# A change to a kernel

A Trainium2 kernel in raw Bass. Each change is traced through the code before it is run; then its result is given, and at the end why.

## The inputs

From the reference program:

~~~python
kernel_name = 'mk_dlrm_tower_d1_rec_r8_270b8a'
~~~

The reference program's inputs, by name, type and shape:

~~~text
dense_ctx: float32 [2048, 16]
ids: int32 [2048, 27]
tbl_0: float32 [12500, 128]
tbl_1: float32 [1250, 128]
tbl_2: float32 [1250, 128]
tbl_3: float32 [125000, 128]
tbl_4: float32 [1250, 128]
tbl_5: float32 [1000, 128]
tbl_6: float32 [12500, 128]
tbl_7: float32 [1250, 128]
tbl_8: float32 [1250, 128]
tbl_9: float32 [12500, 128]
tbl_10: float32 [1250, 128]
tbl_11: float32 [1000, 128]
tbl_12: float32 [12500, 128]
tbl_13: float32 [12500, 128]
tbl_14: float32 [1250, 128]
tbl_15: float32 [1000, 128]
tbl_16: float32 [12500, 128]
tbl_17: float32 [1000, 128]
tbl_18: float32 [1000, 128]
tbl_19: float32 [12500, 128]
tbl_20: float32 [1250, 128]
tbl_21: float32 [12500, 128]
tbl_22: float32 [1250, 128]
tbl_23: float32 [1250, 128]
tbl_24: float32 [1000, 128]
tbl_25: float32 [1000, 128]
tbl_26: float32 [1000, 128]
W_top1: float32 [367, 512]
b_top1: float32 [512]
W_top2: float32 [512, 256]
b_top2: float32 [256]
W_top3: float32 [256, 1]
~~~

## The kernel

This version passes the check below.

~~~python
import numpy as np
SAMPLES, DIM, FEATURES, DENSE = 2048, 128, 27, 16
TILE = 128
TILES = SAMPLES // TILE
UNIT_TILES = 2
UNIT = UNIT_TILES * TILE
UNITS = SAMPLES // UNIT
GROUPS, GROUP = 4, 32
HALF = GROUP // 2
PICKED_ROWS = {5: 1000, 11: 1000, 15: 1000, 17: 1000, 18: 1000, 24: 1000, 25: 1000, 26: 1000, 1: 1250, 2: 1250}
PICKED = list(PICKED_ROWS)
GATHERED = [f for f in range(FEATURES) if f not in PICKED]
NP, NG = len(PICKED), len(GATHERED)
ORDER = GATHERED + PICKED
CHUNKS = [-(-PICKED_ROWS[f] // 128) for f in PICKED]
FIRST = [sum(CHUNKS[:k]) for k in range(NP)]
ALL = sum(CHUNKS)
BUNCHES = 2
BUNCH = max(CHUNKS) // BUNCHES
PER_TILE = NP * BUNCHES // UNIT_TILES
EARLY = NP // 2 * BUNCHES
BEFORE_DOTS = 4
RING = 3
ID_SLOTS = 4
RAW = 4
SHIFTS = (FEATURES - 1) // 2
WRAPPED = FEATURES + SHIFTS
PARTS = 3
ANCHORS = FEATURES // PARTS
PAIRS = ANCHORS * SHIFTS
DENSE_IN = [11, 5, 0]
PART_ROWS = [PAIRS + d for d in DENSE_IN]
H1, H2 = 512, 256
H1C, H2C = H1 // 128, H2 // 128
MLP = H1C + H2C + 1
PER_BANK = 4
BANKFULS = [GATHERED[a:a + PER_BANK] for a in range(0, NG, PER_BANK)]
NB = len(BANKFULS)
TRIPS = [(2 * u, 2 * u + 2) for u in range(UNITS - 1)] + [(TILES - 2, TILES - 1), (TILES - 1, TILES)]
WHOLE = UNITS - 1
ZT_TILES = 4
def first_layer_rows():
    rows = []
    dense = FEATURES * (FEATURES - 1) // 2
    for part in range(PARTS):
        for i in range(part * ANCHORS, (part + 1) * ANCHORS):
            for k in range(1, SHIFTS + 1):
                a, b = sorted((ORDER[i], ORDER[(i + k) % FEATURES]))
                rows.append(b * (b - 1) // 2 + a)
        rows += range(dense, dense + DENSE_IN[part])
        dense += DENSE_IN[part]
        rows += [-1] * (128 - PART_ROWS[part])
    return np.array(rows)
def row_numbers():
    return np.concatenate([n * np.arange(128)[:, None] + np.arange(n)[None, :] for n in CHUNKS], axis=1)
def build(nc, ids, picked_ids, tables, picked_tables, denseT, w1, b1, w2, b2, w3, ident_in, row_of_in, zeros_in, out):
    from contextlib import ExitStack
    import concourse.bass as bass
    from concourse import mybir
    from concourse.alu_op_type import AluOpType as ALU
    F32, F32R, I32, U32 = mybir.dt.float32, mybir.dt.float32r, mybir.dt.int32, mybir.dt.uint32
    ACT = mybir.ActivationFunctionType
    ctx = ExitStack()
    with ctx:
        def sb(name, shape, dt=F32):
            return ctx.enter_context(nc.sbuf_tensor(name, shape, dt))
        def pb(name, banks=1):
            return ctx.enter_context(nc.psum_tensor(name, [128, 512] if banks == 1 else [128, banks, 512], F32))
        def sem(name):
            return ctx.enter_context(nc.semaphore(name))
        ident = sb("ident", [128, 128])
        row_of = sb("row_of", [128, ALL])
        index = sb("index", [128, TILES, FEATURES], I32)
        ids_of = sb("ids_of", [128, ID_SLOTS, UNIT], I32)
        rows = sb("rows", [128, 2, NG, DIM])
        hi = sb("hi", [128, ALL * DIM], F32R)
        lo = sb("lo", [128, ALL * DIM], F32R)
        onehot = sb("onehot", [128, RING, BUNCH, UNIT], F32R)
        pickedT = sb("pickedT", [128, 2, NP, UNIT])
        eT = sb("eT", [128, 2, TILE, FEATURES])
        pairs = sb("pairs", [128, WRAPPED, GROUP])
        packed = sb("packed", [128, FEATURES, SHIFTS])
        zT = sb("zT", [128, PARTS, ZT_TILES * TILE])
        w1s = sb("w1s", [128, PARTS, H1])
        w2s = sb("w2s", [128, H1C, H2])
        w3s = sb("w3s", [128, H2C])
        b1s = sb("b1s", [128, H1C])
        b2s = sb("b2s", [128, H2C])
        h1 = sb("h1", [128, H1C, UNIT])
        h2 = sb("h2", [128, H2C, UNIT])
        ys = sb("ys", [1, 2, UNIT])
        turned = [pb(f"turned{k}") for k in range(2)]
        dots = pb("dots", 2)
        pick = [pb(f"pick{k}") for k in range(2)]
        layer = pb("layer")
        zturn = pb("zturn")
        index_loaded = [sem("index_loaded_first"), sem("index_loaded_rest")]
        gathered = [[sem(f"gathered{k}_{j}") for j in range(NB)] for k in range(2)]
        ident_loaded, row_of_loaded = sem("ident_loaded"), sem("row_of_loaded")
        weights_loaded = sem("weights_loaded")
        table_loaded = [sem(f"table_loaded{k}") for k in range(NP)]
        ids_loaded = [sem(f"ids_loaded{k}") for k in range(ID_SLOTS)]
        hi_split, lo_split = sem("hi_split"), sem("lo_split")
        dots_cleared = sem("dots_cleared")
        turned_filled, turned_copied = sem("turned_filled"), sem("turned_copied")
        onehot_ready, onehot_used = sem("onehot_ready"), sem("onehot_used")
        pick_copied, picked_placed = sem("pick_copied"), sem("picked_placed")
        dots_filled, dots_regrouped = sem("dots_filled"), sem("dots_regrouped")
        pairs_packed = sem("pairs_packed")
        zturn_filled, zT_copied = sem("zturn_filled"), sem("zT_copied")
        dense_loaded = [sem(f"dense_loaded{k}") for k in range(2)]
        layer_filled, layer_copied = sem("layer_filled"), sem("layer_copied")
        y_stored, table_in = [sem(f"y_stored{k}") for k in range(2)], sem("table_in")
        raw_halves = [pickedT[:, 1, :, :].rearrange("p f b -> p (f b)"), eT[:, 1, :, :].rearrange("p b f -> p (b f)")]
        def raw_of(k):
            half, at = raw_halves[k % RAW // 2], k % 2 * max(CHUNKS) * DIM
            return half[:, at:at + CHUNKS[k] * DIM]
        def chunks_of(k):
            return slice(FIRST[k] * DIM, (FIRST[k] + CHUNKS[k]) * DIM)
        def bunch(i):
            u, k, part = i // (NP * BUNCHES), i // BUNCHES % NP, i % BUNCHES
            n = CHUNKS[k] // BUNCHES
            return u, k, range(FIRST[k] + part * n, FIRST[k] + (part + 1) * n)
        def trip_of_unit(u):
            return u if u < WHOLE else len(TRIPS) - 1
        def zT_columns(trip):
            t0, t1 = TRIPS[trip]
            return slice(t0 % ZT_TILES * TILE, (t0 % ZT_TILES + t1 - t0) * TILE)
        def layer_place(trip, m):
            t0, t1 = TRIPS[trip]
            bank = layer if trip < WHOLE else [layer, pick[0], pick[1]][(MLP * (trip - WHOLE) + m) % 3]
            return bank, (t1 - t0) * TILE
        BUNCHES_IN_ALL = UNITS * NP * BUNCHES
        block = ctx.enter_context(nc.Block())
        @block.gpsimd
        def _(pool):
            for n in range(TILES):
                if n < 2:
                    pool.wait_ge(index_loaded[n], 16)
                for a, f in enumerate(GATHERED):
                    if n >= 2 and a % PER_BANK == 0:
                        pool.wait_ge(turned_filled, NB * (n - 2) + a // PER_BANK + 1)
                    pool.indirect_dma_start(
                        rows[:, n % 2, a, :], None, tables[f],
                        bass.IndirectOffsetOnAxis(ap=index[:, n, f:f + 1].bitcast(U32), axis=0),
                    ).then_inc(gathered[n % 2][a // PER_BANK], 16)
        @block.sync
        def _(sp):
            by_tile = ids.rearrange("(n p) f -> p n f", p=TILE)
            def load_ids(i):
                u, k = i // NP, i % NP
                if i >= ID_SLOTS:
                    sp.wait_ge(onehot_ready, BUNCHES * (i - ID_SLOTS + 1))
                sp.dma_start(ids_of[:, i % ID_SLOTS, :],
                             picked_ids[k:k + 1, u * UNIT:(u + 1) * UNIT].partition_broadcast(128)
                             .rearrange("p o b -> p (o b)")).then_inc(ids_loaded[i % ID_SLOTS], 16)
            def load_dense(u):
                if u >= 2:
                    sp.wait_ge(layer_filled, MLP * (u - 2) + H1C)
                at = 0
                for part, d in enumerate(DENSE_IN):
                    if d:
                        sp.dma_start(zT[PAIRS:PAIRS + d, part, u % 2 * UNIT:(u % 2 + 1) * UNIT],
                                     denseT[at:at + d, u * UNIT:(u + 1) * UNIT]).then_inc(dense_loaded[u % 2], 16)
                        at += d
            def store_y(trip):
                t0, t1 = TRIPS[trip]
                sp.wait_ge(layer_copied, MLP * (trip + 1))
                sp.dma_start(out[t0 * TILE:t1 * TILE, :].rearrange("b o -> o b"),
                             ys[:, trip % 2, 0:(t1 - t0) * TILE]).then_inc(y_stored[trip % 2], 16)
            sp.dma_start(index[:, 0, :], by_tile[:, 0, :]).then_inc(index_loaded[0], 16)
            load_ids(0)
            sp.dma_start(raw_of(0), picked_tables[0]).then_inc(table_loaded[0], 16)
            sp.dma_start(index[:, 1:TILES, :], by_tile[:, 1:TILES, :]).then_inc(index_loaded[1], 16)
            for k in range(1, NP):
                if k < ID_SLOTS:
                    load_ids(k)
                elif k - 1 >= ID_SLOTS:
                    load_ids(k - 1)
                if k >= RAW:
                    sp.wait_ge(lo_split, k - RAW + 1)
                sp.dma_start(raw_of(k), picked_tables[k]).then_inc(table_loaded[k], 16)
            load_ids(NP - 1)
            sp.dma_start(w1s[:, :, :], w1.rearrange("(a r) n -> r a n", a=PARTS)).then_inc(weights_loaded, 16)
            sp.dma_start(w2s[:, :, :], w2.rearrange("(c p) n -> p c n", p=128)).then_inc(weights_loaded, 16)
            sp.dma_start(w3s[:, :], w3).then_inc(weights_loaded, 16)
            sp.dma_start(b1s[:, :], b1).then_inc(weights_loaded, 16)
            sp.dma_start(b2s[:, :], b2).then_inc(weights_loaded, 16)
            for part in range(1, PARTS):
                r = PART_ROWS[part]
                sp.dma_start(zT[r:128, part, :], zeros_in[0:128 - r, :]).then_inc(weights_loaded, 16)
            load_dense(0)
            load_dense(1)
            for u in range(1, UNITS):
                for k in range(NP):
                    load_ids(u * NP + k)
                    if k == NP // 2:
                        if u >= 2:
                            load_dense(u)
                        if u >= 3:
                            store_y(u - 3)
            for trip in range(UNITS - 3, len(TRIPS)):
                store_y(trip)
            for k in range(2):
                sp.wait_ge(y_stored[k], 16 * len(range(k, len(TRIPS), 2)))
        @block.scalar
        def _(act):
            act.dma_start(row_of[:, :], row_of_in).then_inc(row_of_loaded, 16)
            act.dma_start(ident[:, :], ident_in).then_inc(ident_loaded, 16)
            def split_high(k):
                act.wait_ge(table_loaded[k], 16)
                nc.scalar.copy(hi[:, chunks_of(k)], raw_of(k)).then_inc(hi_split, 1)
            def copy_turned(n, j):
                if j == 0 and n >= 2:
                    act.wait_ge(dots_filled, 2 * (n - 1))
                if j == 0 and n == 1:
                    act.wait_ge(lo_split, NP)
                act.wait_ge(turned_filled, NB * n + j + 1)
                a, fs = j * PER_BANK, len(BANKFULS[j])
                nc.scalar.copy(eT[:, n % 2, :, a:a + fs],
                               turned[(NB * n + j) % 2][:, 0:fs * TILE].rearrange("p (f b) -> p b f", f=fs))\
                  .then_inc(turned_copied, 1)
            picks_seen = [0]
            def copy_picks(count):
                for i in range(picks_seen[0], picks_seen[0] + count):
                    u, k, _ = bunch(i)
                    if i % BUNCHES == BUNCHES - 1:
                        if u >= 2 and k == 0:
                            act.wait_ge(picked_placed, UNIT_TILES * (u - 1))
                        act.wait_ge(onehot_used, i + 1)
                        nc.scalar.copy(pickedT[:, u % 2, k, :], pick[(u * NP + k) % 2][:, 0:UNIT])\
                          .then_inc(pick_copied, 1)
                picks_seen[0] += count
            def place_picked(n):
                u, t = n // UNIT_TILES, n % UNIT_TILES
                if n >= 2:
                    act.wait_ge(dots_filled, 2 * (n - 1))
                act.wait_ge(pick_copied, NP * (u + 1))
                nc.scalar.copy(eT[:, n % 2, :, NG:FEATURES],
                               pickedT[:, u % 2, :, t * TILE:(t + 1) * TILE].rearrange("p f b -> p b f"))\
                  .then_inc(picked_placed, 1)
            def pack(n):
                act.wait_ge(dots_regrouped, n + 1)
                if n >= 1:
                    act.wait_ge(zturn_filled, n)
                flat = pairs[:, :, :].rearrange("p j i -> p (j i)")
                by_anchor = bass.AP(flat.tensor, flat.offset + GROUP,
                                    [list(flat.ap[0]), [GROUP + 1, FEATURES], [GROUP, SHIFTS]])
                nc.scalar.copy(packed[:, :, :], by_anchor).then_inc(pairs_packed, 1)
            def copy_zT(n):
                act.wait_ge(zturn_filled, n + 1)
                if n >= ZT_TILES:
                    act.wait_ge(layer_filled, MLP * (n // UNIT_TILES - 2) + H1C)
                at = n % ZT_TILES * TILE
                nc.scalar.copy(zT[0:PAIRS, :, at:at + TILE],
                               zturn[0:PAIRS, 0:PARTS * TILE].rearrange("p (a b) -> p a b", a=PARTS))\
                  .then_inc(zT_copied, 1)
            def copy_layer(trip, m):
                act.wait_ge(layer_filled, MLP * trip + m + 1)
                bank, n = layer_place(trip, m)
                if m < H1C:
                    op = nc.scalar.activation(h1[:, m, 0:n], bank[:, 0:n], ACT.Relu, bias=b1s[:, m:m + 1])
                elif m < H1C + H2C:
                    op = nc.scalar.activation(h2[:, m - H1C, 0:n], bank[:, 0:n], ACT.Relu,
                                              bias=b2s[:, m - H1C:m - H1C + 1])
                else:
                    if trip >= 2:
                        act.wait_ge(y_stored[trip % 2], 16 * (trip // 2))
                    op = nc.scalar.copy(ys[:, trip % 2, 0:n], bank[0:1, 0:n])
                op.then_inc(layer_copied, 1)
            act.wait_ge(dots_cleared, 1)
            nc.scalar.copy(ys[:, 0, 0:1], dots[0:1, 0, 0:1]).then_inc(table_in, 1)
            for k in range(NP // 2):
                split_high(k)
                if k > 0:
                    copy_picks(BUNCHES)
            copy_picks(BUNCHES)
            split_high(NP // 2)
            split_high(NP // 2 + 1)
            for n in range(TILES - 1):
                u = n // 2 - 1
                copy_turned(n, 0)
                copy_picks(2)
                if n % 2 == 1 and u >= 0:
                    copy_layer(u, 1)
                elif u >= 1:
                    copy_layer(u - 1, 5)
                copy_turned(n, 1)
                if n == 0:
                    split_high(NP // 2 + 2)
                copy_picks(2)
                if n % 2 == 1 and u >= 0:
                    copy_layer(u, 2)
                elif u >= 1:
                    copy_layer(u - 1, 6)
                copy_turned(n, 2)
                if n == 0:
                    split_high(NP // 2 + 3)
                copy_picks(2)
                if n % 2 == 1 and u >= 0:
                    copy_layer(u, 3)
                copy_turned(n, 3)
                if n == 0:
                    split_high(NP // 2 + 4)
                else:
                    pack(n - 1)
                copy_picks(2)
                if n == 0:
                    act.wait_ge(weights_loaded, 16 * (PARTS + 4))
                else:
                    copy_zT(n - 1)
                if n % 2 == 1:
                    place_picked(n)
                    if u >= 0:
                        copy_layer(u, 4)
                copy_turned(n, 4)
                copy_picks(2)
                if n % 2 == 0:
                    place_picked(n)
                    if u >= 0:
                        copy_layer(u, 0)
            n, u = TILES - 1, WHOLE - 1
            copy_turned(n, 0)
            copy_layer(u, 1)
            copy_layer(u, 2)
            place_picked(n)
            copy_layer(u, 3)
            copy_layer(u, 4)
            copy_turned(n, 1)
            pack(n - 1)
            copy_zT(n - 1)
            for m in range(5, MLP):
                copy_layer(u, m)
            for m in range(H1C):
                copy_layer(WHOLE, m)
            copy_turned(n, 2)
            for m in range(H1C, MLP):
                copy_layer(WHOLE, m)
            copy_turned(n, 3)
            copy_turned(n, 4)
            pack(n)
            copy_zT(n)
            for m in range(MLP):
                copy_layer(WHOLE + 1, m)
        @block.vector
        def _(dve):
            nc.vector.memset(dots[:, :, :], 0.0).then_inc(dots_cleared, 1)
            dve.wait_ge(row_of_loaded, 16)
            def one_hots(i):
                u, k, chunks = bunch(i)
                n = len(chunks)
                at = u * NP + k
                if i % BUNCHES == 0:
                    dve.wait_ge(ids_loaded[at % ID_SLOTS], 16 * (at // ID_SLOTS + 1))
                if i >= RING:
                    dve.wait_ge(onehot_used, i - RING + 1)
                nc.vector.tensor_tensor(
                    onehot[:, i % RING, 0:n, :],
                    ids_of[:, at % ID_SLOTS, :].unsqueeze(1).to_broadcast([128, n, UNIT]),
                    row_of[:, chunks.start:chunks.stop].unsqueeze(2).to_broadcast([128, n, UNIT]),
                    ALU.is_equal).then_inc(onehot_ready, 1)
            def split_low(k):
                dve.wait_ge(hi_split, k + 1)
                part = chunks_of(k)
                nc.vector.tensor_tensor(lo[:, part], raw_of(k), hi[:, part].bitcast(F32),
                                        ALU.subtract).then_inc(lo_split, 1)
            def regroup(n):
                dve.wait_ge(dots_filled, 2 * (n + 1))
                if n >= 1:
                    dve.wait_ge(pairs_packed, n)
                by_pair = dots[:, :, 0:HALF * FEATURES].rearrange("p h (q j) -> p j h q", q=HALF)
                nc.vector.transpose(pairs[:, 0:FEATURES, :].rearrange("p j (h q) -> p j h q", h=2), by_pair)
                nc.vector.transpose(pairs[:, FEATURES:WRAPPED, :].rearrange("p j (h q) -> p j h q", h=2),
                                    by_pair[:, 0:SHIFTS, :, :]).then_inc(dots_regrouped, 1)
            for k in range(NP):
                for part in range(BUNCHES):
                    one_hots(k * BUNCHES + part)
                split_low(k)
            at = NP * BUNCHES
            for n in range(TILES):
                upto = min(EARLY + PER_TILE * (n + 1) + BEFORE_DOTS + RING - 1, BUNCHES_IN_ALL)
                while at < upto:
                    one_hots(at)
                    at += 1
                regroup(n)
        @block.tensor
        def _(pe):
            def turn_rows(n, j):
                pe.wait_ge(gathered[n % 2][j], 16 * len(BANKFULS[j]) * (n // 2 + 1))
                if NB * n + j >= 2:
                    pe.wait_ge(turned_copied, NB * n + j - 1)
                for c in range(len(BANKFULS[j])):
                    op = nc.tensor.transpose(turned[(NB * n + j) % 2][:, c * TILE:(c + 1) * TILE],
                                             rows[:, n % 2, j * PER_BANK + c, :], ident[:, :])
                op.then_inc(turned_filled, 1)
            picks_done = [0]
            def picks(count):
                for i in range(picks_done[0], picks_done[0] + count):
                    u, k, chunks = bunch(i)
                    at = u * NP + k
                    bank = pick[at % 2]
                    if i % BUNCHES == 0 and at >= 2:
                        pe.wait_ge(pick_copied, at - 1)
                    if u == 0 and i % BUNCHES == 0:
                        pe.wait_ge(lo_split, k + 1)
                    pe.wait_ge(onehot_ready, i + 1)
                    for c, chunk in enumerate(chunks):
                        part = slice(chunk * DIM, (chunk + 1) * DIM)
                        first = chunk == FIRST[k]
                        last = chunk == FIRST[k] + CHUNKS[k] - 1
                        nc.tensor.matmul(bank[:, 0:UNIT], hi[:, part], onehot[:, i % RING, c, :], start=first, stop=False)
                        op = nc.tensor.matmul(bank[:, 0:UNIT], lo[:, part], onehot[:, i % RING, c, :], start=False, stop=last)
                    op.then_inc(onehot_used, 1)
                picks_done[0] += count
            def dot_products(n, h):
                if h == 0:
                    pe.wait_ge(turned_copied, NB * (n + 1))
                    pe.wait_ge(picked_placed, n + 1)
                    if n == 0:
                        pe.wait_ge(dots_cleared, 1)
                    else:
                        pe.wait_ge(dots_regrouped, n)
                for q in range(HALF):
                    for g in range(GROUPS):
                        b = g * GROUP + h * HALF + q
                        op = nc.tensor.matmul(dots[g * 32:g * 32 + FEATURES, h, q * FEATURES:(q + 1) * FEATURES],
                                              eT[:, n % 2, b, :], eT[:, n % 2, b, :], start=True, stop=True,
                                              tile_position=(0, 32 * g))
                op.then_inc(dots_filled, 1)
            def turn_pairs(n):
                pe.wait_ge(pairs_packed, n + 1)
                if n >= 1:
                    pe.wait_ge(zT_copied, n)
                for part in range(PARTS):
                    src = packed[:, part * ANCHORS:(part + 1) * ANCHORS, :].rearrange("p i k -> p (i k)")
                    op = nc.tensor.transpose(zturn[0:PAIRS, part * TILE:(part + 1) * TILE], src, ident[:, :])
                op.then_inc(zturn_filled, 1)
            def dense_layer(trip, m):
                t0, t1 = TRIPS[trip]
                if m == 0:
                    pe.wait_ge(zT_copied, t1)
                    pe.wait_ge(dense_loaded[min(trip, WHOLE) % 2], 32 * (min(trip, WHOLE) // 2 + 1))
                bank, n = layer_place(trip, m)
                result = MLP * trip + m
                if trip < WHOLE:
                    if result > 0:
                        pe.wait_ge(layer_copied, result)
                else:
                    before = 0 if m < H1C else H1C if m < H1C + H2C else H1C + H2C
                    pe.wait_ge(layer_copied, max(MLP * trip + before, result - 2, MLP * WHOLE))
                    if result == MLP * WHOLE:
                        pe.wait_ge(pick_copied, UNITS * NP)
                cols = zT_columns(trip)
                if m < H1C:
                    terms = [(w1s[:, p, m * 128:(m + 1) * 128], zT[:, p, cols]) for p in range(PARTS)]
                elif m < H1C + H2C:
                    a = (m - H1C) * 128
                    terms = [(w2s[:, c, a:a + 128], h1[:, c, 0:n]) for c in range(H1C)]
                else:
                    terms = [(w3s[:, c:c + 1], h2[:, c, 0:n]) for c in range(H2C)]
                to = bank[0:128 if m < MLP - 1 else 1, 0:n]
                for i, (w, x) in enumerate(terms):
                    op = nc.tensor.matmul(to, w, x, start=i == 0, stop=i == len(terms) - 1)
                op.then_inc(layer_filled, 1)
            picks(EARLY)
            pe.wait_ge(ident_loaded, 16)
            for n in range(TILES - 1):
                u = n // 2 - 1
                turn_rows(n, 0)
                picks(2)
                if n % 2 == 1 and u >= 0:
                    dense_layer(u, 1)
                elif u >= 1:
                    dense_layer(u - 1, 5)
                turn_rows(n, 1)
                if n >= 1:
                    dot_products(n - 1, 0)
                picks(2)
                if n % 2 == 1 and u >= 0:
                    dense_layer(u, 2)
                elif u >= 1:
                    dense_layer(u - 1, 6)
                turn_rows(n, 2)
                if n >= 1:
                    dot_products(n - 1, 1)
                picks(2)
                if n % 2 == 1 and u >= 0:
                    dense_layer(u, 3)
                turn_rows(n, 3)
                picks(2)
                if n == 0:
                    pe.wait_ge(weights_loaded, 16 * (PARTS + 4))
                else:
                    turn_pairs(n - 1)
                if n % 2 == 1 and u >= 0:
                    dense_layer(u, 4)
                turn_rows(n, 4)
                picks(2)
                if n % 2 == 0 and u >= 0:
                    dense_layer(u, 0)
            n, u = TILES - 1, WHOLE - 1
            turn_rows(n, 0)
            dense_layer(u, 1)
            dense_layer(u, 2)
            dot_products(n - 1, 0)
            dot_products(n - 1, 1)
            dense_layer(u, 3)
            dense_layer(u, 4)
            turn_rows(n, 1)
            turn_pairs(n - 1)
            for m in range(5, MLP):
                dense_layer(u, m)
            for m in range(H1C):
                dense_layer(WHOLE, m)
            turn_rows(n, 2)
            for m in range(H1C, MLP):
                dense_layer(WHOLE, m)
            turn_rows(n, 3)
            turn_rows(n, 4)
            dot_products(n, 0)
            dot_products(n, 1)
            turn_pairs(n)
            for m in range(MLP):
                dense_layer(WHOLE + 1, m)
def kernel(**inputs):
    import concourse.bacc as bacc
    from concourse import mybir
    from concourse.bass_utils import run_bass_kernel_spmd
    nc = bacc.Bacc("TRN2", target_bir_lowering=False, num_devices=1)
    ids = np.ascontiguousarray(inputs["ids"])
    w1 = np.asarray(inputs["W_top1"])
    w1 = np.concatenate([w1, np.zeros((1, H1), w1.dtype)])
    arrays = {
        "ids": ids,
        "picked_ids": np.ascontiguousarray(ids.T[PICKED]),
        "denseT": np.ascontiguousarray(np.asarray(inputs["dense_ctx"]).T),
        "w1": np.ascontiguousarray(w1[first_layer_rows()]),
        "b1": np.ascontiguousarray(np.asarray(inputs["b_top1"]).reshape(H1C, 128).T),
        "w2": np.ascontiguousarray(inputs["W_top2"]),
        "b2": np.ascontiguousarray(np.asarray(inputs["b_top2"]).reshape(H2C, 128).T),
        "w3": np.ascontiguousarray(np.asarray(inputs["W_top3"]).reshape(H2C, 128).T),
        "ident_in": np.eye(128, dtype=np.float32),
        "row_of_in": row_numbers().astype(np.float32),
        "zeros_in": np.zeros((128 - PAIRS, ZT_TILES * TILE), np.float32),
    }
    for f in GATHERED:
        arrays[f"tbl_{f}"] = np.ascontiguousarray(inputs[f"tbl_{f}"])
    for f, n in zip(PICKED, CHUNKS):
        padded = np.zeros((128 * n, DIM), np.float32)
        padded[:PICKED_ROWS[f]] = np.asarray(inputs[f"tbl_{f}"])
        arrays[f"picked_{f}"] = padded.reshape(128, n * DIM)
    aps = {n: nc.dram_tensor(f"in_{n}", a.shape, mybir.dt.from_np(a.dtype), kind="ExternalInput").ap()
           for n, a in arrays.items()}
    tables = {f: aps.pop(f"tbl_{f}") for f in GATHERED}
    picked_tables = [aps.pop(f"picked_{f}") for f in PICKED]
    out = nc.dram_tensor("out_y", [SAMPLES, 1], mybir.dt.float32, kind="ExternalOutput").ap()
    build(nc, tables=tables, picked_tables=picked_tables, out=out, **aps)
    result = run_bass_kernel_spmd(nc, [{f"in_{n}": a for n, a in arrays.items()}], core_ids=[0])
    return result.results[0]["out_y"]
~~~

## The check

Each version is built for the chip and then run in the instruction-level simulator with its race detector on. The run must end, and the outputs must be finite and agree with the reference within bounds. A version can fail by a data race, a semaphore race, a deadlock, NaN or inf, wrong values, a read of memory that it has not written, or a refusal by the build. The simulator fills memory that was never written with NaN and refuses most reads of bytes that still belong to an earlier tile.

## Change 1, to the kernel above

~~~diff
--- before.py
+++ after.py
@@ -9,20 +9,29 @@
 HALF = GROUP // 2
 PICKED_ROWS = {5: 1000, 11: 1000, 15: 1000, 17: 1000, 18: 1000, 24: 1000, 25: 1000, 26: 1000, 1: 1250, 2: 1250}
 PICKED = list(PICKED_ROWS)
+LAST_IN = range(UNITS)
 GATHERED = [f for f in range(FEATURES) if f not in PICKED]
 NP, NG = len(PICKED), len(GATHERED)
-ORDER = GATHERED + PICKED
+ORDER = GATHERED + PICKED[::-1]
 CHUNKS = [-(-PICKED_ROWS[f] // 128) for f in PICKED]
 FIRST = [sum(CHUNKS[:k]) for k in range(NP)]
 ALL = sum(CHUNKS)
+PICKS = [(u, k) for u in range(UNITS) for k in range(NP) if k < NP - 1 or u in LAST_IN]
 BUNCHES = 2
 BUNCH = max(CHUNKS) // BUNCHES
-PER_TILE = NP * BUNCHES // UNIT_TILES
-EARLY = NP // 2 * BUNCHES
-BEFORE_DOTS = 4
+BUNCHES_IN_ALL = BUNCHES * len(PICKS)
+FIRST_PICK = [sum(1 for v, _ in PICKS if v < u) for u in range(UNITS + 1)]
 RING = 3
 ID_SLOTS = 4
 RAW = 4
+TURN_EARLY = 6
+def bunches_in(n):
+    u = n // UNIT_TILES + 1
+    if u >= UNITS:
+        return (0,) * 5
+    both = BUNCHES * (FIRST_PICK[u + 1] - FIRST_PICK[u])
+    mine = both // 2 if n % UNIT_TILES else both - both // 2
+    return tuple((mine + 4 - j) // 5 for j in range(5))
 SHIFTS = (FEATURES - 1) // 2
 WRAPPED = FEATURES + SHIFTS
 PARTS = 3
@@ -34,8 +43,13 @@
 H1C, H2C = H1 // 128, H2 // 128
 MLP = H1C + H2C + 1
 PER_BANK = 4
-BANKFULS = [GATHERED[a:a + PER_BANK] for a in range(0, NG, PER_BANK)]
-NB = len(BANKFULS)
+NB = -(-(NG + 1) // PER_BANK)
+def gathered_in(n):
+    return GATHERED if n // UNIT_TILES in LAST_IN else GATHERED + PICKED[-1:]
+def bank_of(n, j):
+    return j * PER_BANK, min(PER_BANK, len(gathered_in(n)) - j * PER_BANK)
+def gathers_until(n, j):
+    return sum(bank_of(m, j)[1] for m in range(n % 2, n + 1, 2))
 TRIPS = [(2 * u, 2 * u + 2) for u in range(UNITS - 1)] + [(TILES - 2, TILES - 1), (TILES - 1, TILES)]
 WHOLE = UNITS - 1
 ZT_TILES = 4
@@ -72,7 +86,7 @@
         row_of = sb("row_of", [128, ALL])
         index = sb("index", [128, TILES, FEATURES], I32)
         ids_of = sb("ids_of", [128, ID_SLOTS, UNIT], I32)
-        rows = sb("rows", [128, 2, NG, DIM])
+        rows = sb("rows", [128, 2, NG + 1, DIM])
         hi = sb("hi", [128, ALL * DIM], F32R)
         lo = sb("lo", [128, ALL * DIM], F32R)
         onehot = sb("onehot", [128, RING, BUNCH, UNIT], F32R)
@@ -93,10 +107,10 @@
         dots = pb("dots", 2)
         pick = [pb(f"pick{k}") for k in range(2)]
         layer = pb("layer")
-        zturn = pb("zturn")
+        numbers = pb("numbers")
         index_loaded = [sem("index_loaded_first"), sem("index_loaded_rest")]
         gathered = [[sem(f"gathered{k}_{j}") for j in range(NB)] for k in range(2)]
-        ident_loaded, row_of_loaded = sem("ident_loaded"), sem("row_of_loaded")
+        ident_loaded, row_of_loaded, numbers_ready = sem("ident_loaded"), sem("row_of_loaded"), sem("numbers_ready")
         weights_loaded = sem("weights_loaded")
         table_loaded = [sem(f"table_loaded{k}") for k in range(NP)]
         ids_loaded = [sem(f"ids_loaded{k}") for k in range(ID_SLOTS)]
@@ -110,7 +124,7 @@
         zturn_filled, zT_copied = sem("zturn_filled"), sem("zT_copied")
         dense_loaded = [sem(f"dense_loaded{k}") for k in range(2)]
         layer_filled, layer_copied = sem("layer_filled"), sem("layer_copied")
-        y_stored, table_in = [sem(f"y_stored{k}") for k in range(2)], sem("table_in")
+        y_stored = [sem(f"y_stored{k}") for k in range(2)]
         raw_halves = [pickedT[:, 1, :, :].rearrange("p f b -> p (f b)"), eT[:, 1, :, :].rearrange("p b f -> p (b f)")]
         def raw_of(k):
             half, at = raw_halves[k % RAW // 2], k % 2 * max(CHUNKS) * DIM
@@ -118,11 +132,9 @@
         def chunks_of(k):
             return slice(FIRST[k] * DIM, (FIRST[k] + CHUNKS[k]) * DIM)
         def bunch(i):
-            u, k, part = i // (NP * BUNCHES), i // BUNCHES % NP, i % BUNCHES
+            (u, k), part = PICKS[i // BUNCHES], i % BUNCHES
             n = CHUNKS[k] // BUNCHES
             return u, k, range(FIRST[k] + part * n, FIRST[k] + (part + 1) * n)
-        def trip_of_unit(u):
-            return u if u < WHOLE else len(TRIPS) - 1
         def zT_columns(trip):
             t0, t1 = TRIPS[trip]
             return slice(t0 % ZT_TILES * TILE, (t0 % ZT_TILES + t1 - t0) * TILE)
@@ -130,25 +142,31 @@
             t0, t1 = TRIPS[trip]
             bank = layer if trip < WHOLE else [layer, pick[0], pick[1]][(MLP * (trip - WHOLE) + m) % 3]
             return bank, (t1 - t0) * TILE
-        BUNCHES_IN_ALL = UNITS * NP * BUNCHES
+        def results_before(n):
+            if n == TILES - 1:
+                return MLP * (WHOLE + 1)
+            if n == TILES - 2:
+                return MLP * WHOLE
+            return max(0, MLP * ((n + 1) // 2 - 1) + (H1C if n % 2 == 0 else 0))
+        all_tables = tables | {PICKED[-1]: picked_tables[-1].rearrange("p (c d) -> (p c) d", d=DIM)}
         block = ctx.enter_context(nc.Block())
         @block.gpsimd
         def _(pool):
             for n in range(TILES):
                 if n < 2:
                     pool.wait_ge(index_loaded[n], 16)
-                for a, f in enumerate(GATHERED):
+                for a, f in enumerate(gathered_in(n)):
                     if n >= 2 and a % PER_BANK == 0:
                         pool.wait_ge(turned_filled, NB * (n - 2) + a // PER_BANK + 1)
                     pool.indirect_dma_start(
-                        rows[:, n % 2, a, :], None, tables[f],
+                        rows[:, n % 2, a, :], None, all_tables[f],
                         bass.IndirectOffsetOnAxis(ap=index[:, n, f:f + 1].bitcast(U32), axis=0),
                     ).then_inc(gathered[n % 2][a // PER_BANK], 16)
         @block.sync
         def _(sp):
             by_tile = ids.rearrange("(n p) f -> p n f", p=TILE)
             def load_ids(i):
-                u, k = i // NP, i % NP
+                u, k = PICKS[i]
                 if i >= ID_SLOTS:
                     sp.wait_ge(onehot_ready, BUNCHES * (i - ID_SLOTS + 1))
                 sp.dma_start(ids_of[:, i % ID_SLOTS, :],
@@ -175,7 +193,7 @@
             for k in range(1, NP):
                 if k < ID_SLOTS:
                     load_ids(k)
-                elif k - 1 >= ID_SLOTS:
+                elif k > ID_SLOTS:
                     load_ids(k - 1)
                 if k >= RAW:
                     sp.wait_ge(lo_split, k - RAW + 1)
@@ -191,14 +209,13 @@
                 sp.dma_start(zT[r:128, part, :], zeros_in[0:128 - r, :]).then_inc(weights_loaded, 16)
             load_dense(0)
             load_dense(1)
-            for u in range(1, UNITS):
-                for k in range(NP):
-                    load_ids(u * NP + k)
-                    if k == NP // 2:
-                        if u >= 2:
-                            load_dense(u)
-                        if u >= 3:
-                            store_y(u - 3)
+            for i in range(NP, len(PICKS)):
+                load_ids(i)
+                u, k = PICKS[i]
+                if k == NP // 2 and u >= 3:
+                    store_y(u - 3)
+                    load_dense(u - 1)
+            load_dense(UNITS - 1)
             for trip in range(UNITS - 3, len(TRIPS)):
                 store_y(trip)
             for k in range(2):
@@ -216,7 +233,7 @@
                 if j == 0 and n == 1:
                     act.wait_ge(lo_split, NP)
                 act.wait_ge(turned_filled, NB * n + j + 1)
-                a, fs = j * PER_BANK, len(BANKFULS[j])
+                a, fs = bank_of(n, j)
                 nc.scalar.copy(eT[:, n % 2, :, a:a + fs],
                                turned[(NB * n + j) % 2][:, 0:fs * TILE].rearrange("p (f b) -> p b f", f=fs))\
                   .then_inc(turned_copied, 1)
@@ -226,18 +243,20 @@
                     u, k, _ = bunch(i)
                     if i % BUNCHES == BUNCHES - 1:
                         if u >= 2 and k == 0:
-                            act.wait_ge(picked_placed, UNIT_TILES * (u - 1))
+                            act.wait_ge(picked_placed, 2 * UNIT_TILES * (u - 1))
                         act.wait_ge(onehot_used, i + 1)
-                        nc.scalar.copy(pickedT[:, u % 2, k, :], pick[(u * NP + k) % 2][:, 0:UNIT])\
+                        nc.scalar.copy(pickedT[:, u % 2, NP - 1 - k, :], pick[i // BUNCHES % 2][:, 0:UNIT])\
                           .then_inc(pick_copied, 1)
                 picks_seen[0] += count
-            def place_picked(n):
+            def place_picked(n, part):
                 u, t = n // UNIT_TILES, n % UNIT_TILES
-                if n >= 2:
+                if n >= 2 and part == 0:
                     act.wait_ge(dots_filled, 2 * (n - 1))
-                act.wait_ge(pick_copied, NP * (u + 1))
-                nc.scalar.copy(eT[:, n % 2, :, NG:FEATURES],
-                               pickedT[:, u % 2, :, t * TILE:(t + 1) * TILE].rearrange("p f b -> p b f"))\
+                if part == 0:
+                    act.wait_ge(pick_copied, FIRST_PICK[u + 1])
+                at, to = ((0 if u in LAST_IN else 1), NP // 2) if part == 0 else (NP // 2, NP)
+                nc.scalar.copy(eT[:, n % 2, :, NG + at:NG + to],
+                               pickedT[:, u % 2, at:to, t * TILE:(t + 1) * TILE].rearrange("p f b -> p b f"))\
                   .then_inc(picked_placed, 1)
             def pack(n):
                 act.wait_ge(dots_regrouped, n + 1)
@@ -250,10 +269,10 @@
             def copy_zT(n):
                 act.wait_ge(zturn_filled, n + 1)
                 if n >= ZT_TILES:
-                    act.wait_ge(layer_filled, MLP * (n // UNIT_TILES - 2) + H1C)
+                    act.wait_ge(layer_filled, MLP * (n // 2 - 2) + H1C)
                 at = n % ZT_TILES * TILE
                 nc.scalar.copy(zT[0:PAIRS, :, at:at + TILE],
-                               zturn[0:PAIRS, 0:PARTS * TILE].rearrange("p (a b) -> p a b", a=PARTS))\
+                               layer[0:PAIRS, 0:PARTS * TILE].rearrange("p (a b) -> p a b", a=PARTS))\
                   .then_inc(zT_copied, 1)
             def copy_layer(trip, m):
                 act.wait_ge(layer_filled, MLP * trip + m + 1)
@@ -268,69 +287,63 @@
                         act.wait_ge(y_stored[trip % 2], 16 * (trip // 2))
                     op = nc.scalar.copy(ys[:, trip % 2, 0:n], bank[0:1, 0:n])
                 op.then_inc(layer_copied, 1)
-            act.wait_ge(dots_cleared, 1)
-            nc.scalar.copy(ys[:, 0, 0:1], dots[0:1, 0, 0:1]).then_inc(table_in, 1)
-            for k in range(NP // 2):
-                split_high(k)
-                if k > 0:
-                    copy_picks(BUNCHES)
-            copy_picks(BUNCHES)
-            split_high(NP // 2)
-            split_high(NP // 2 + 1)
+            act.wait_ge(row_of_loaded, 16)
+            nc.scalar.copy(numbers[:, 0:ALL], row_of[:, :]).then_inc(numbers_ready, 1)
+            split_high(0)
+            split_high(1)
+            for k in range(FIRST_PICK[1]):
+                if k + 2 < NP:
+                    split_high(k + 2)
+                copy_picks(BUNCHES)
+                if k == TURN_EARLY:
+                    for j in range(NB):
+                        copy_turned(0, j)
+            act.wait_ge(weights_loaded, 16 * (PARTS + 4))
+            place_picked(0, 0)
+            place_picked(0, 1)
             for n in range(TILES - 1):
-                u = n // 2 - 1
-                copy_turned(n, 0)
-                copy_picks(2)
-                if n % 2 == 1 and u >= 0:
-                    copy_layer(u, 1)
-                elif u >= 1:
-                    copy_layer(u - 1, 5)
-                copy_turned(n, 1)
-                if n == 0:
-                    split_high(NP // 2 + 2)
-                copy_picks(2)
-                if n % 2 == 1 and u >= 0:
+                u, b = n // 2 - 1, bunches_in(n)
+                if n > 0:
+                    copy_turned(n, 0)
+                copy_picks(b[0])
+                if u >= 0 and n % 2:
                     copy_layer(u, 2)
                 elif u >= 1:
                     copy_layer(u - 1, 6)
-                copy_turned(n, 2)
-                if n == 0:
-                    split_high(NP // 2 + 3)
-                copy_picks(2)
-                if n % 2 == 1 and u >= 0:
+                if n > 0:
+                    copy_turned(n, 1)
+                    place_picked(n, 0)
+                copy_picks(b[1])
+                if u >= 0 and n % 2:
                     copy_layer(u, 3)
-                copy_turned(n, 3)
-                if n == 0:
-                    split_high(NP // 2 + 4)
-                else:
+                if n > 0:
+                    copy_turned(n, 2)
+                    place_picked(n, 1)
+                copy_picks(b[2])
+                if n > 0:
+                    copy_turned(n, 3)
                     pack(n - 1)
-                copy_picks(2)
-                if n == 0:
-                    act.wait_ge(weights_loaded, 16 * (PARTS + 4))
-                else:
+                copy_picks(b[3])
+                if n > 0:
                     copy_zT(n - 1)
-                if n % 2 == 1:
-                    place_picked(n)
-                    if u >= 0:
-                        copy_layer(u, 4)
-                copy_turned(n, 4)
-                copy_picks(2)
-                if n % 2 == 0:
-                    place_picked(n)
-                    if u >= 0:
-                        copy_layer(u, 0)
+                if u >= 0:
+                    copy_layer(u, 4 if n % 2 else 0)
+                if n > 0:
+                    copy_turned(n, 4)
+                copy_picks(b[4])
+                if u >= 0:
+                    copy_layer(u, 5 if n % 2 else 1)
             n, u = TILES - 1, WHOLE - 1
             copy_turned(n, 0)
-            copy_layer(u, 1)
             copy_layer(u, 2)
-            place_picked(n)
             copy_layer(u, 3)
-            copy_layer(u, 4)
+            place_picked(n, 0)
+            place_picked(n, 1)
+            pack(n - 1)
+            for m in range(H1C, MLP):
+                copy_layer(u, m)
             copy_turned(n, 1)
-            pack(n - 1)
             copy_zT(n - 1)
-            for m in range(5, MLP):
-                copy_layer(u, m)
             for m in range(H1C):
                 copy_layer(WHOLE, m)
             copy_turned(n, 2)
@@ -345,11 +358,10 @@
         @block.vector
         def _(dve):
             nc.vector.memset(dots[:, :, :], 0.0).then_inc(dots_cleared, 1)
-            dve.wait_ge(row_of_loaded, 16)
+            dve.wait_ge(numbers_ready, 1)
             def one_hots(i):
                 u, k, chunks = bunch(i)
-                n = len(chunks)
-                at = u * NP + k
+                n, at = len(chunks), i // BUNCHES
                 if i % BUNCHES == 0:
                     dve.wait_ge(ids_loaded[at % ID_SLOTS], 16 * (at // ID_SLOTS + 1))
                 if i >= RING:
@@ -357,7 +369,7 @@
                 nc.vector.tensor_tensor(
                     onehot[:, i % RING, 0:n, :],
                     ids_of[:, at % ID_SLOTS, :].unsqueeze(1).to_broadcast([128, n, UNIT]),
-                    row_of[:, chunks.start:chunks.stop].unsqueeze(2).to_broadcast([128, n, UNIT]),
+                    numbers[:, chunks.start:chunks.stop].unsqueeze(2).to_broadcast([128, n, UNIT]),
                     ALU.is_equal).then_inc(onehot_ready, 1)
             def split_low(k):
                 dve.wait_ge(hi_split, k + 1)
@@ -372,24 +384,27 @@
                 nc.vector.transpose(pairs[:, 0:FEATURES, :].rearrange("p j (h q) -> p j h q", h=2), by_pair)
                 nc.vector.transpose(pairs[:, FEATURES:WRAPPED, :].rearrange("p j (h q) -> p j h q", h=2),
                                     by_pair[:, 0:SHIFTS, :, :]).then_inc(dots_regrouped, 1)
+            at = 0
             for k in range(NP):
-                for part in range(BUNCHES):
-                    one_hots(k * BUNCHES + part)
+                for part in range(BUNCHES if k < FIRST_PICK[1] else 0):
+                    one_hots(at)
+                    at += 1
                 split_low(k)
-            at = NP * BUNCHES
+            used = BUNCHES * FIRST_PICK[1]
             for n in range(TILES):
-                upto = min(EARLY + PER_TILE * (n + 1) + BEFORE_DOTS + RING - 1, BUNCHES_IN_ALL)
-                while at < upto:
+                used += sum(bunches_in(n))
+                more = sum(bunches_in(n + 1)[0:2]) if n + 1 < TILES else 0
+                while at < min(used + more + RING - 1, BUNCHES_IN_ALL):
                     one_hots(at)
                     at += 1
                 regroup(n)
         @block.tensor
         def _(pe):
             def turn_rows(n, j):
-                pe.wait_ge(gathered[n % 2][j], 16 * len(BANKFULS[j]) * (n // 2 + 1))
+                pe.wait_ge(gathered[n % 2][j], 16 * gathers_until(n, j))
                 if NB * n + j >= 2:
                     pe.wait_ge(turned_copied, NB * n + j - 1)
-                for c in range(len(BANKFULS[j])):
+                for c in range(bank_of(n, j)[1]):
                     op = nc.tensor.transpose(turned[(NB * n + j) % 2][:, c * TILE:(c + 1) * TILE],
                                              rows[:, n % 2, j * PER_BANK + c, :], ident[:, :])
                 op.then_inc(turned_filled, 1)
@@ -397,11 +412,11 @@
             def picks(count):
                 for i in range(picks_done[0], picks_done[0] + count):
                     u, k, chunks = bunch(i)
-                    at = u * NP + k
+                    at = i // BUNCHES
                     bank = pick[at % 2]
                     if i % BUNCHES == 0 and at >= 2:
                         pe.wait_ge(pick_copied, at - 1)
-                    if u == 0 and i % BUNCHES == 0:
+                    if u <= 1 and i % BUNCHES == 0:
                         pe.wait_ge(lo_split, k + 1)
                     pe.wait_ge(onehot_ready, i + 1)
                     for c, chunk in enumerate(chunks):
@@ -415,7 +430,7 @@
             def dot_products(n, h):
                 if h == 0:
                     pe.wait_ge(turned_copied, NB * (n + 1))
-                    pe.wait_ge(picked_placed, n + 1)
+                    pe.wait_ge(picked_placed, 2 * (n + 1))
                     if n == 0:
                         pe.wait_ge(dots_cleared, 1)
                     else:
@@ -431,9 +446,11 @@
                 pe.wait_ge(pairs_packed, n + 1)
                 if n >= 1:
                     pe.wait_ge(zT_copied, n)
+                if results_before(n) > 0:
+                    pe.wait_ge(layer_copied, results_before(n))
                 for part in range(PARTS):
                     src = packed[:, part * ANCHORS:(part + 1) * ANCHORS, :].rearrange("p i k -> p (i k)")
-                    op = nc.tensor.transpose(zturn[0:PAIRS, part * TILE:(part + 1) * TILE], src, ident[:, :])
+                    op = nc.tensor.transpose(layer[0:PAIRS, part * TILE:(part + 1) * TILE], src, ident[:, :])
                 op.then_inc(zturn_filled, 1)
             def dense_layer(trip, m):
                 t0, t1 = TRIPS[trip]
@@ -445,11 +462,13 @@
                 if trip < WHOLE:
                     if result > 0:
                         pe.wait_ge(layer_copied, result)
+                    if m == H1C and trip < WHOLE - 1:
+                        pe.wait_ge(zT_copied, t1 + 1)
                 else:
                     before = 0 if m < H1C else H1C if m < H1C + H2C else H1C + H2C
                     pe.wait_ge(layer_copied, max(MLP * trip + before, result - 2, MLP * WHOLE))
                     if result == MLP * WHOLE:
-                        pe.wait_ge(pick_copied, UNITS * NP)
+                        pe.wait_ge(pick_copied, len(PICKS))
                 cols = zT_columns(trip)
                 if m < H1C:
                     terms = [(w1s[:, p, m * 128:(m + 1) * 128], zT[:, p, cols]) for p in range(PARTS)]
@@ -462,54 +481,54 @@
                 for i, (w, x) in enumerate(terms):
                     op = nc.tensor.matmul(to, w, x, start=i == 0, stop=i == len(terms) - 1)
                 op.then_inc(layer_filled, 1)
-            picks(EARLY)
             pe.wait_ge(ident_loaded, 16)
+            for k in range(FIRST_PICK[1]):
+                picks(BUNCHES)
+                if k == TURN_EARLY:
+                    for j in range(NB):
+                        turn_rows(0, j)
+            pe.wait_ge(weights_loaded, 16 * (PARTS + 4))
             for n in range(TILES - 1):
-                u = n // 2 - 1
-                turn_rows(n, 0)
-                picks(2)
-                if n % 2 == 1 and u >= 0:
-                    dense_layer(u, 1)
-                elif u >= 1:
-                    dense_layer(u - 1, 5)
-                turn_rows(n, 1)
-                if n >= 1:
-                    dot_products(n - 1, 0)
-                picks(2)
-                if n % 2 == 1 and u >= 0:
+                u, b = n // 2 - 1, bunches_in(n)
+                if n > 0:
+                    turn_rows(n, 0)
+                picks(b[0])
+                if u >= 0 and n % 2:
                     dense_layer(u, 2)
                 elif u >= 1:
                     dense_layer(u - 1, 6)
-                turn_rows(n, 2)
-                if n >= 1:
+                if n > 0:
+                    dot_products(n - 1, 0)
+                    turn_rows(n, 1)
+                picks(b[1])
+                if u >= 0 and n % 2:
+                    dense_layer(u, 3)
+                if n > 0:
                     dot_products(n - 1, 1)
-                picks(2)
-                if n % 2 == 1 and u >= 0:
-                    dense_layer(u, 3)
-                turn_rows(n, 3)
-                picks(2)
-                if n == 0:
-                    pe.wait_ge(weights_loaded, 16 * (PARTS + 4))
-                else:
+                    turn_rows(n, 2)
+                picks(b[2])
+                if n > 0:
+                    turn_rows(n, 3)
+                picks(b[3])
+                if n > 0:
                     turn_pairs(n - 1)
-                if n % 2 == 1 and u >= 0:
-                    dense_layer(u, 4)
-                turn_rows(n, 4)
-                picks(2)
-                if n % 2 == 0 and u >= 0:
-                    dense_layer(u, 0)
+                if u >= 0:
+                    dense_layer(u, 4 if n % 2 else 0)
+                if n > 0:
+                    turn_rows(n, 4)
+                picks(b[4])
+                if u >= 0:
+                    dense_layer(u, 5 if n % 2 else 1)
             n, u = TILES - 1, WHOLE - 1
+            dot_products(n - 1, 0)
             turn_rows(n, 0)
-            dense_layer(u, 1)
             dense_layer(u, 2)
-            dot_products(n - 1, 0)
+            dense_layer(u, 3)
             dot_products(n - 1, 1)
-            dense_layer(u, 3)
-            dense_layer(u, 4)
+            for m in range(H1C, MLP):
+                dense_layer(u, m)
             turn_rows(n, 1)
             turn_pairs(n - 1)
-            for m in range(5, MLP):
-                dense_layer(u, m)
             for m in range(H1C):
                 dense_layer(WHOLE, m)
             turn_rows(n, 2)
~~~

### Trace

1. The diff in order.
 - Constants: `LAST_IN`, `PICKS`, `FIRST_PICK`, `bunches_in`, reversed `PICKED` in `ORDER`; `NB`, `bank_of`, `gathers_until` replace `BANKFULS`.
 - `rows` grows to NG + 1 slots. The `zturn` bank goes and a `numbers` bank comes; `table_in` goes and `numbers_ready` comes.
 - `bunch` reads `PICKS`; `results_before` and `all_tables` are new.
 - Pool gathers through `gathered_in`. SP merges its loop and moves `load_dense` and `store_y`.
 - ACT: `place_picked` splits in two, `pickedT` slots are reversed, `copy_zT` reads `layer`, the schedule is new, and tile 0 is turned early.
 - DVE: one-hots read `numbers`; a new look-ahead.
 - PE: `turn_pairs` writes `layer`; new waits and schedule.

2. Constants. `LAST_IN = range(UNITS)` holds every unit, so `PICKS` has 80 entries and `FIRST_PICK[u]` is 10u. `gathered_in(n)` is always the 17 features. `NB` = ceil(18/4) = 5, and `bank_of` gives 4,4,4,4,1, as before. `gathers_until(n, j)` is bank size times n//2+1, the old number. `bunches_in(n)`: mine = 10, giving (2,2,2,2,2); for n = 14 it gives zeros. The total is 20 + 14·10 = 160 = `BUNCHES_IN_ALL`. No removed name (`EARLY`, `PER_TILE`, `BANKFULS`, `zturn`) remains in use.

3. Feature order. Pick k lands in `pickedT[:, u % 2, NP - 1 - k, :]`, and `place_picked` copies positions 0..5 then 5..10 to NG onward. Position p therefore holds PICKED[9-p], as `ORDER` now says, and `first_layer_rows` sorts pairs from that `ORDER`. Weights and pairs agree.

4. Space and operands. SBUF grows by 1024 bytes to about 205,740 of about 212,992 bytes: it fits with some 7 KiB over. PSUM: turned 2, dots 2, pick 2, layer 1, numbers 1 = 8 banks. ACT writes `numbers` in fp32, 84 columns, legal by the Trainium skill's PSUM page (4-byte writes). The DVE compare has `ids_of` in SBUF and `numbers` in PSUM, and the same page allows one PSUM tensor input. `dve.wait_ge(numbers_ready, 1)` precedes the first read; nothing writes that bank later.

5. Do raw tables get overwritten early? `raw_of` lives in `pickedT[:, 1]` and `eT[:, 1]`. Unit 1 copies into `pickedT[:, 1]` begin at n = 0, before `copy_turned(1, 0)` waits for `lo_split`. But each such copy waits `onehot_used` ≥ 22 or more, and PE passed `pe.wait_ge(lo_split, k + 1)` with k = 9 during unit 0. All ten raw reads are finished. `eT[:, 1]` is first written behind `act.wait_ge(lo_split, NP)`. The early `copy_turned(0, j)` touches only `eT[:, 0]`.

6. Startup progress. ACT at k = 7 runs `split_high(9)`, whose DMA needs `lo_split` ≥ 6. DVE must have issued one-hot 11, needing `onehot_used` ≥ 9, or PE through pick 4; picks 0..6 have been copied by then. At k = 6 both engines do five turn/copy steps in the same order. Weights are issued after `load_ids(9)`, which needs `onehot_ready` ≥ 12: reachable.

7. The shared `layer` bank: may `turn_pairs` overwrite an uncopied result? PE at n even runs (u-1,6), turn_pairs(n-1), (u,0), (u,1); at n odd (u,2), (u,3), turn_pairs(n-1), (u,4), (u,5).
 - n = 4: turn_pairs(3) follows result 6; `results_before(3)` = 7·1 = 7.
 - n = 5: turn_pairs(4) follows (1,3); `results_before(4)` = 7·1 + 4 = 11.
 - Tail: turn_pairs(14) follows trips 0..6, 49; turn_pairs(15) follows trip 7, 56.
 Each equals the results issued so far, so the bank is drained.

8. And may a layer overwrite pairs not yet copied? (u,0) waits `zT_copied` ≥ t1 = 2u+2 = n, which includes tile n-1. (u,4) waits t1+1 = 2u+3 = n on odd n. For u = 6 that wait is skipped, yet (6,4) stands before turn_pairs(14). (7,0) waits 15; (8,0) waits 16, before any later use of `layer`. PE's other layers are chained behind these.

9. Does ACT match this? At n = 5 ACT copies (1,2), (1,3), then `pack(4)`, `copy_zT(4)`, (1,4), (1,5). PE's turn_pairs(4) needs `pairs_packed` 5 and `layer_copied` 11, both earlier on ACT. In the tail, `pack(14)` needs regroup(14), which needs dots_filled 30; PE issues dot_products(14,1) after (6,3), which ACT has already copied. Layers 4..6 then match, then turn 1, zT 14, trip 7.

10. DVE look-ahead against dots. At n = 3: used 60, more 4, so one-hots run to bunch 65, which needs `onehot_used` ≥ 63, bunch 62, in PE's n = 4 b[1]. dot_products(3,1) follows b[1], so regroup(3) is reachable. PE's b[2] uses 64 and 65, already made; b[3] needs 66, made after regroup(3). No cycle.

11. SP's moved stores: could they starve ids? At u = 3, k = 5 SP waits `layer_copied` ≥ 7, trip 0's m = 6, at n = 4 after b[0]. Pick 36 is bunch 72, used at n = 5; DVE asks for it only after regroup(3). Last case: u = 7 waits 35, trip 4, at n = 12 b[0]; pick 76 is bunch 152, used at n = 13. `load_dense(2)` comes after n = 4 b[0] and is needed at n = 6. `load_dense(7)` waits 39, the last first-layer read of trip 5 on those columns.

12. Buffer reuse. `place_picked` raises `picked_placed` by two, and waits became 2·(n+1) on PE and 2·UNIT_TILES·(u-1) on ACT. Unit 2's copies write `pickedT[:, 0]` after count 4, tiles 0 and 1 placed. Part 1 skips `dots_filled` and `pick_copied`, but part 0 took both on the same engine. `ys`: trip 5 waits for store 3, issued at u = 6, well before n = 14.

13. Removed waits: `dots_cleared` on ACT went with its only dots read. DVE's `row_of_loaded` wait moved to ACT, which now alone reads `row_of`. PE still waits `dots_cleared` at n = 0.

14. Weighing: the riskiest access is `turn_pairs` into `layer`. It is closed by `pe.wait_ge(layer_copied, results_before(n))` one way and by `pe.wait_ge(zT_copied, t1 + 1)` with the m == 0 wait the other. No fault was found, so a pass is forecast.

Verdict before the run: it passes the check (chance of passing: 90 in 100).

### Result

The version passed the check. It also gave the right result on a Trainium2 chip.

## Why change 1 passed

A near version deadlocked:

~~~text
DeadlockException: Deadlock detected!
simulate(): machine quiescent with 42 timeline(s) still parked — deadlock:
  core 0 I-1158: parked on SemWait { wait: SyncWait { sync_type: semaphore, id: 147, ant_name: Some("layer_copied"), wait_mode: sem_ge_imm, wait_value: Some(49), wait_reg: None }, receive_overhead_ns: 0 }
  core 0 I-1766: parked on SemWait { wait: SyncWait { sync_type: semaphore, id: 146, ant_name: Some("layer_filled"), wait_mode: sem_ge_imm, wait_value: Some(47), wait_reg: None }, receive_overhead_ns: 8 }
[cut]
~~~

From that version to this one:

~~~diff
--- before.py
+++ after.py
@@ -146,5 +146,8 @@
             if n == TILES - 1:
                 return MLP * (WHOLE + 1)
-            return max(0, MLP * ((n + 1) // 2 - 1) + (H1C - 1 if n % 2 == 0 else -1))
+            if n == TILES - 2:
+                return MLP * WHOLE
+            return max(0, MLP * ((n + 1) // 2 - 1) + (H1C if n % 2 == 0 else 0))
+        all_tables = tables | {PICKED[-1]: picked_tables[-1].rearrange("p (c d) -> (p c) d", d=DIM)}
         block = ctx.enter_context(nc.Block())
         @block.gpsimd
@@ -157,5 +160,5 @@
                         pool.wait_ge(turned_filled, NB * (n - 2) + a // PER_BANK + 1)
                     pool.indirect_dma_start(
-                        rows[:, n % 2, a, :], None, tables[f],
+                        rows[:, n % 2, a, :], None, all_tables[f],
                         bass.IndirectOffsetOnAxis(ap=index[:, n, f:f + 1].bitcast(U32), axis=0),
                     ).then_inc(gathered[n % 2][a // PER_BANK], 16)
@@ -296,6 +299,4 @@
                     for j in range(NB):
                         copy_turned(0, j)
-            if FIRST_PICK[1] < NP:
-                split_high(NP - 1) if FIRST_PICK[1] + 2 < NP else None
             act.wait_ge(weights_loaded, 16 * (PARTS + 4))
             place_picked(0, 0)
@@ -462,5 +463,5 @@
                     if result > 0:
                         pe.wait_ge(layer_copied, result)
-                    if m == H1C:
+                    if m == H1C and trip < WHOLE - 1:
                         pe.wait_ge(zT_copied, t1 + 1)
                 else:
~~~

The easiest break is the tail, where trip 6 and tile 14's pairs take turns in `layer`. PE issues `dense_layer(6, 4)` before `turn_pairs(14)`, and ACT's `copy_zT(14)` follows that transpose. The line that keeps it from hanging is `if m == H1C and trip < WHOLE - 1:`, which leaves trip 6 out of the `zT_copied` wait.

The near version had only `if m == H1C:`. `TRIPS[6]` is (12, 14), so PE asked at (6, 4) for `zT_copied` 15. That count comes only from `copy_zT(14)`, which needs `turn_pairs(14)`, later on PE's own queue: a cycle. PE's parked line is cut, but the two shown fit. `layer_filled` 47 = 7·6 + 4 + 1 is ACT in `copy_layer(6, 4)`; `layer_copied` 49 = 7·7 is likely SP in `store_y(6)`.

Skipping the wait is safe: tile 13's pairs were already out, because (6, 0) waits `zT_copied` 14, and tile 14's are written after (6, 4) to (6, 6). For trips 0 to 5 the wait stays and is satisfiable, since `turn_pairs(t1)` stands before (u, 4) on odd tiles.

The deciding rule comes from the code: an in-order queue cannot wait for a count that its own later instruction leads to. The message agrees.

The trace in hindsight. The forecast was right. Step 8 decided it: for u = 6 "that wait is skipped, yet (6,4) stands before turn_pairs(14)", and step 9 checked ACT's matching tail order. Step 8 gave the skip as safe for the bank and did not say that keeping the wait would hang; the near run shows that side. Recounted: 205,740 SBUF bytes, 8 PSUM banks, 160 bunches, results 7, 11, 49 and 56, one-hot limit 65, stores at 7 and 35, and load 39 all hold. The result settles the startup, look-ahead and store-order doubts of steps 6, 10 and 11 for this schedule.

To carry over. When two uses come to share one PSUM bank and waits are added to alternate them, evaluate each wait for the last trips of a reordered tail, and check that the instruction leading to its count is not later on the waiting engine's own queue.
